# A change to a kernel

A Trainium2 kernel in raw Bass. Each change is traced through the code before it is run; then its result is given, and at the end why.

## The inputs

The reference program's inputs, by name, type and shape:

~~~text
x: float32 [8, 256, 128]
ctx_1024: float32 [8, 256, 128]
mask_B_ik0: int32 [8]
mask_BxS2_bk0: bool [8, 256]
L0_attn_q_w: float32 [128, 128]
L0_attn_k_w: float32 [128, 128]
L0_attn_v_w: float32 [128, 128]
L0_attn_o_w: float32 [128, 128]
L0_attn_q_b: float32 [128]
L0_attn_k_b: float32 [128]
L0_attn_v_b: float32 [128]
L0_attn_o_b: float32 [128]
L0_attn_ln_q_g: float32 [128]
L0_attn_ln_q_b: float32 [128]
L0_attn_ln_k_g: float32 [128]
L0_attn_ln_k_b: float32 [128]
L0_attn_ln_v_g: float32 [128]
L0_attn_ln_v_b: float32 [128]
L0_attn_beta_param: float32 [16]
L0_xattn_wq: float32 [128, 128]
L0_xattn_bq: float32 [128]
L0_xattn_wk: float32 [128, 128]
L0_xattn_bk: float32 [128]
L0_xattn_wv: float32 [128, 128]
L0_xattn_bv: float32 [128]
L0_xattn_wo: float32 [128, 128]
L0_xattn_bo: float32 [128]
L0_xattn_pos_bias: float32 [256, 256]
L0_xattn_gamma: float32 [128]
L0_xattn_beta: float32 [128]
L0_xattn_w1: float32 [128, 512]
L0_xattn_b1: float32 [512]
L0_xattn_w2: float32 [512, 128]
L0_xattn_b2: float32 [128]
L0_ffn_router_w: float32 [8, 128]
L0_ffn_rg: float32 [8, 128, 512]
L0_ffn_ru: float32 [8, 128, 512]
L0_ffn_rd: float32 [8, 512, 128]
L0_ffn_sg: float32 [128, 1024]
L0_ffn_su: float32 [128, 1024]
L0_ffn_sd: float32 [1024, 128]
L1_attn_q_w: float32 [128, 128]
L1_attn_k_w: float32 [128, 128]
L1_attn_v_w: float32 [128, 128]
L1_attn_conv_q_w: float32 [128, 4]
L1_attn_conv_k_w: float32 [128, 4]
L1_attn_conv_v_w: float32 [128, 4]
L1_attn_b_w: float32 [128, 8]
L1_attn_mix_w: float32 [128, 8]
L1_attn_mix_b: float32 [8]
L1_attn_mix_bias: float32 [8]
L1_attn_o_norm_w: float32 [16]
L1_attn_o_w: float32 [128, 128]
L1_xattn_w_q: float32 [1024, 128]
L1_xattn_b_q: float32 [1024]
L1_xattn_w_k: float32 [1024, 128]
L1_xattn_b_k: float32 [1024]
L1_xattn_w_v: float32 [1024, 128]
L1_xattn_b_v: float32 [1024]
L1_xattn_w_o: float32 [128, 1024]
L1_xattn_b_o: float32 [128]
L1_ffn_gate_w: float32 [8, 128]
L1_ffn_gate_b: float32 [8]
L1_ffn_w1: float32 [8, 128, 256]
L1_ffn_b1: float32 [8, 256]
L1_ffn_w2: float32 [8, 256, 128]
L1_ffn_b2: float32 [8, 128]
L2_attn_slope_rate: float32 [8, 1, 1]
L2_attn_qkvu_w: float32 [512, 128]
L2_attn_qkvu_b: float32 [512]
L2_attn_out_w: float32 [128, 128]
L2_attn_out_b: float32 [128]
L2_attn_theta: float32 [8, 1, 16]
L2_xattn_rms_scale: float32 [128]
L2_xattn_q_w: float32 [4, 128, 32]
L2_xattn_kv_w: float32 [2, 1, 128, 32]
L2_xattn_out_w: float32 [4, 32, 128]
L2_ffn_clip_x: float32 [1]
L2_ffn_clip_down: float32 [1]
L2_ffn_w_gate: float32 [352, 128]
L2_ffn_w_up: float32 [352, 128]
L2_ffn_w_down: float32 [128, 352]
L3_attn_Wq: float32 [128, 128]
L3_attn_bq: float32 [128]
L3_attn_Wk: float32 [128, 128]
L3_attn_bk: float32 [128]
L3_attn_Wv: float32 [128, 128]
L3_attn_bv: float32 [128]
L3_attn_Wo: float32 [128, 128]
L3_attn_bo: float32 [128]
L3_xattn_Wq: float32 [128, 128]
L3_xattn_bq: float32 [128]
L3_xattn_Wk: float32 [128, 128]
L3_xattn_bk: float32 [128]
L3_xattn_Wv: float32 [128, 128]
L3_xattn_bv: float32 [128]
L3_xattn_Wo: float32 [128, 128]
L3_xattn_bo: float32 [128]
L3_ffn_in_proj_w: float32 [384, 128]
L3_ffn_in_proj_b: float32 [384]
L3_ffn_out_proj_w: float32 [128, 128]
L3_ffn_out_proj_b: float32 [128]
L3_ffn_ln1_g: float32 [128]
L3_ffn_ln1_b: float32 [128]
L3_ffn_ln2_g: float32 [128]
L3_ffn_ln2_b: float32 [128]
L3_ffn_wg: float32 [128, 8]
L3_ffn_w1: float32 [8, 128, 512]
L3_ffn_b1: float32 [8, 512]
L3_ffn_w2: float32 [8, 512, 128]
L3_ffn_b2: float32 [8, 128]
~~~

## The kernel

This version passes the check below. Parts that the changes do not touch are left out, as marked.

~~~python
import numpy as np
import concourse.bass as bass
from concourse import mybir
F32 = mybir.dt.float32
BF16 = mybir.dt.bfloat16
I32 = mybir.dt.int32
U8 = mybir.dt.uint8
U32 = mybir.dt.uint32
ACT = mybir.ActivationFunctionType
ALU = mybir.AluOpType
AX = mybir.AxisListType
P = 128
B, S = 8, 256
N = B * S
CH = 512
# ... lines 16 to 23 left out
        self.sem = nc.alloc_semaphore(name)
# ... lines 25 to 31 left out
        self.eng, self.sem, self.n = eng, sem, 0
# ... lines 33 to 47 left out
class Core:
    SIGNALS = [
# ... lines 50 to 52 left out
        "qk_ready", "qk_taken", "v_ready", "v_taken", "out_added", "mixed_ready", "mixed_taken", "out_turned",
        "out_copied", "out_product", "aux_pe", "aux_v", "aux_s", "aux_p", "aux_pe2", "aux_v2", "aux_s2", "aux_pe3",
# ... lines 55 to 67 left out
    def __init__(self, nc, slots, packs):
# ... lines 69 to 89 left out
        self.psum = nc.alloc_psum_tensor("psum", [P, 8, CH], F32)
# ... lines 91 to 93 left out
        self.T = nc.alloc_sbuf_tensor("tiles", [P, 4, N], F32)
# ... lines 95 to 118 left out
        self.core, self.off = core, 0
# ... lines 120 to 149 left out
        srcs, ws, bias, res = waiting_output(c)
        project_stage(c, [(srcs, ws, bias, None, c.X, res)])
def norm_stage(c, src, dst, eps, centre=True, gain=None, shift=None, times=None, grow=1.0, before=None, add=None,
# ... lines 153 to 196 left out
    with nc.Block() as block:
        @block.tensor
        def _(pe):
# ... lines 200 to 240 left out
            def follow(i):
# ... lines 242 to 248 left out
                for j, job in enumerate(jobs):
# ... lines 250 to 254 left out
                    elif job_banks[s] == 5:
# ... lines 256 to 276 left out
        def _(dve):
# ... lines 278 to 319 left out
            for s, (i, j) in enumerate(steps):
# ... lines 321 to 325 left out
                elif by_vector[s]:
# ... lines 327 to 462 left out
    c.product_taken.advance(ns)
    c.product_taken_v.advance(nv)
def attention_stage(c, H, dh, q_src, k_src, v_src, wq, bq, wk, bk, wv, bv, wo, bo, scale=1.0,
                    head_scale=None, mask=None, prepare_mask=None, mask_words=0, shared_kv=False, top=0,
                    residual2=None, skip_max=False, still_values=False, causal=False, ready_qk=False):
    nc = c.nc
    nt = len(wq)
    per_tile = H // nt
    pitch = P // per_tile
    gpt = per_tile // 2
    NG = H // 2
    vg = P // (2 * dh)
    vw = dh if shared_kv else P
    U = 4
    rows = 32 if dh < 32 else dh
    TURN = 3
    MIX = 3 if skip_max else 4
    COPY = MIX + 1
    OUT = COPY + 1 if ready_qk else COPY
    SQ = max(8 // NG, 2)
    W = SQ * NG
    NIT = B // SQ
    VR = {1: 8, 2: 4}.get(vg, 2)
    ve = P if skip_max else dh
    nvh = vw // dh
    a = Arena(c)
    qb, kb = a.take(2, S), a.take(2, S)
    vsb = a.take(2, S)
    vb = a.take(VR, 2, nvh * ve)
    probs = None if skip_max else a.take(2, U, S)
    raw = a.take(2, U, S) if (mask or top) else None
    rest = a.take(2, U, S) if top else None
    turned = a.take(2, 2, 2, S)
    otok = a.take(2, 2, P)
    oT = a.take(2, S)
    rowmax, nbias = a.take(2, U), a.take(2, U)
    top8 = a.take(2, U, max(top // 8, 1), 8)
    sums, rest_sums, kept_sums, rsum = a.take(4, U), a.take(4, U), a.take(4, U), a.take(4, U)
    mb = a.take(mask_words) if mask_words else None
    gate = a.take(1)
    ident = c.w("identity")
    def bank(i):
        return c.psum[:, i, :]
    def pair(g):
        return c.psum[:, 2 * (g % 2):2 * (g % 2) + 2, :]
    def scores(g):
        return pair(g).rearrange("p a (q k) -> p (a q) k", k=S)
    def turn(head):
        return bank(4 + head).rearrange("p (n x) -> p n x", x=P)
    tiles = [(q, kt) for kt in range(2) for q in range(2) if not causal or q >= kt]
    turned_words = len(tiles) * P
    mixed = None if still_values else c.psum[:, 6, 0:U * ve].rearrange("p (u d) -> p u d", d=ve)
    held = c.psum[:, 6, S:2 * S]
    beside_scores = causal and still_values
    def value_place(g):
        if beside_scores:
            return c.psum[:, 2 * ((g - 1) % 2):2 * ((g - 1) % 2) + 2, P:P + vw]
        place = c.psum[:, 7, S:2 * S] if ready_qk else c.psum[:, 6, :]
        return place[:, 0:2 * vw].rearrange("p (t v) -> p t v", t=2)
    def seen(u):
        return P if causal and u % 2 == 0 else S
    def turned_tiles(k, head):
        return turned[:, k % 2, head].rearrange("p t s -> p (t s)")[:, 0:turned_words]
    def starts_tile(g):
        return g % gpt == 0
    def starts_values(g):
        return g % (NG if shared_kv else vg) == 0
    def ends_output(g):
        return g % vg == vg - 1
    def sequence_rows(x, it, g, base, lo, n):
        return x[base:base + rows, bass.ds(seq_of(it, g) * S + lo, n)]
    def values(g):
        return vb[:, (g // (NG if shared_kv else vg)) % VR]
    per = {"q": W // gpt, "v": W // (NG if shared_kv else vg), "o": W // vg, "g": W, "b": SQ}
    def after(sig, kind, it, n):
        return sig.base + it * per[kind] + n + 1
    def queries_taken(it, g):
        return c.qk_taken.base + it * 2 * per["q"] + 2 * tile_n(g) + 2
    def mix_taken(it, g):
        if still_values:
            return c.out_copied, after(c.out_copied, "o", it, (g + 1) // vg - 1)
        return c.mixed_taken, after(c.mixed_taken, "g", it, g)
    TAIL = OUT + 1
    tile_n = lambda g: g // gpt
    val_n = lambda g: g // (NG if shared_kv else vg)
    out_n = lambda g: g // vg
    seq_of = lambda it, g: it * SQ + g // NG
    def engine(eng, step, chain=None):
        def steps(it, first, lo, hi):
            for t in range(lo, hi):
                step(it, t, lambda g: g < W and (g >= 0 or not first))
            if chain is not None:
                chain.clear()
        steps(0, True, 0, W)
        if ready_qk:
            for it in range(1, NIT):
                steps(it, False, 0, W)
        else:
            with eng.Fori(1, NIT) as it:
                steps(it, False, 0, W)
        steps(NIT - 1, False, W, W + TAIL)
    with nc.Block() as block:
        @block.gpsimd
        def _(pool):
            def step(it, t, ok):
                if t < W and t % NG == 0:
                    if ok(t - 2 * NG):
                        pool.wait_ge(c.v_ready.sem, after(c.v_ready, "v", it, val_n(t - NG) - 1))
                    sequence = v_src[:, bass.ds(seq_of(it, t) * S, S)]
                    nc.gpsimd.tensor_copy(vsb[:, (t // NG) % 2], sequence).then_inc(c.staged.sem, 1)
                g = t - 2
                if still_values and ok(g):
# ... lines 575 to 584 left out
                    nc.gpsimd.tensor_tensor(probs[:, g % 2], probs[:, g % 2], rest[:, g % 2], ALU.subtract) \
                        .then_inc(c.probs_picked.sem, 1)
            if residual2 is not None:
                nc.gpsimd.tensor_tensor(c.X[:, :], c.X[:, :], residual2[:, :], ALU.add).then_inc(c.aux_p.sem, 1)
            engine(pool, step)
        @block.tensor
        def _(pe):
            def make_values(it, g):
                if g % NG == 0:
                    pe.wait_ge(c.staged.sem, after(c.staged, "b", it, g // NG))
                lo = 0 if shared_kv else g % NG // vg * P
                for kt in range(2):
                    mm = nc.tensor.matmul(value_place(g)[:, kt, :], vsb[:, (g // NG) % 2, kt * P:(kt + 1) * P],
                                          wv[:, lo:lo + vw], start=True, stop=True)
                mm.then_inc(c.v_ready.sem, 1)
            def step(it, t, ok):
                g = t - 1
                if beside_scores and ok(t - 2):
                    pe.wait_ge(c.v_taken.sem, after(c.v_taken, "v", it, val_n(min(t, W + 1) - 2)))
                if ok(g):
                    if starts_tile(g) and not ready_qk:
                        pe.wait_ge(c.qk_taken.sem, queries_taken(it, g))
                    if ok(g - 2):
                        pe.wait_ge(c.probs_ready.sem, after(c.probs_ready, "g", it, g - 2))
                    hs = g % NG * 2
                    for u in range(U):
                        h = hs + u // 2
                        base = (h % per_tile) * pitch
                        half = slice((u % 2) * P, (u % 2 + 1) * P)
                        if ready_qk:
                            mm = nc.tensor.matmul(scores(g)[:, u, :], sequence_rows(q_src, it, g, base, half.start, P),
                                                  sequence_rows(k_src, it, g, base, 0, S), start=True, stop=True,
                                                  tile_position=(base, 0))
                            continue
                        q = qb[base:base + rows, tile_n(g) % 2, :]
                        k = kb[base:base + rows, tile_n(g) % 2, :]
                        lhs, rhs = (k[:, half], q) if skip_max else (q[:, half], k)
                        mm = nc.tensor.matmul(scores(g)[:, u, 0:seen(u)], lhs, rhs[:, 0:seen(u)], start=True, stop=True,
                                              tile_position=(base, 0))
                    mm.then_inc(c.scores_ready.sem, 1)
                g = t
                if g < W and beside_scores:
                    make_values(it, g)
                if g < W and starts_tile(g) and not ready_qk:
                    if ok(g - MIX - 1):
                        sig, count = mix_taken(it, g - MIX - 1)
                        pe.wait_ge(sig.sem, count)
                    if ok(g - 1) and ok(val_n(g - 1)) and not beside_scores:
                        pe.wait_ge(c.v_taken.sem, after(c.v_taken, "v", it, val_n(g - 1)))
                    i = g % NG // gpt
                    src = bass.ds(seq_of(it, g) * S, S)
                    nc.tensor.matmul(bank(6)[:, 0:S], wk[i], k_src[:, src], start=True, stop=True) \
                        .then_inc(c.qk_ready.sem, 1)
                    if ok(g - OUT - 1):
                        pe.wait_ge(c.out_added.sem, after(c.out_added, "o", it, (g - OUT) // vg - 1))
                    if ok(g - gpt):
                        pe.wait_ge(c.qk_taken.sem, queries_taken(it, g - gpt))
                    nc.tensor.matmul(bank(7)[:, 0:S], wq[i], q_src[:, src], start=True, stop=True) \
                        .then_inc(c.qk_ready.sem, 1)
                k3 = t - TURN
                turns = ok(k3) and not skip_max
                def turn_head(head):
                    for q, kt in tiles:
                        mm = nc.tensor.transpose(turn(head)[:, tiles.index((q, kt)), :],
                                                 probs[:, k3 % 2, 2 * head + q, kt * P:(kt + 1) * P], ident)
                    mm.then_inc(c.probs_turned.sem, 1)
                if turns:
                    ready = c.probs_picked if top or still_values else c.probs_ready
                    pe.wait_ge(ready.sem, after(ready, "g", it, k3))
                    if ok(k3 - 1):
                        pe.wait_ge(c.turned_copied_s.sem, after(c.turned_copied_s, "g", it, k3 - 1))
                    turn_head(0)
                if g < W and starts_values(g) and not beside_scores:
                    if not ready_qk:
                        pe.wait_ge(c.qk_taken.sem, queries_taken(it, g) - 1)
                    elif ok(g - NG):
                        pe.wait_ge(c.v_taken.sem, after(c.v_taken, "v", it, val_n(g - NG)))
                        if ok(g - OUT - 1):
                            pe.wait_ge(c.out_added.sem, after(c.out_added, "o", it, out_n(g - OUT - 1)))
                    make_values(it, g)
                o = t - OUT
                out = ok(o) and ends_output(o)
                if out and not still_values:
                    if g < W and starts_tile(g):
                        pe.wait_ge(c.qk_taken.sem, queries_taken(it, g))
                    elif ok(o - vg):
                        pe.wait_ge(c.out_added.sem, after(c.out_added, "o", it, out_n(o) - 1))
                    pe.wait_ge(c.mixed_taken.sem, after(c.mixed_taken, "g", it, o))
                    for qt in range(2):
                        mm = nc.tensor.transpose(bank(7)[:, qt * P:(qt + 1) * P], otok[:, out_n(o) % 2, qt, :], ident)
                    mm.then_inc(c.out_turned.sem, 1)
                if turns:
# ... lines 677 to 682 stand in the diff
                        pe.wait_ge(c.probs_ready.sem, after(c.probs_ready, "g", it, m))
                    else:
                        pe.wait_ge(c.turned_copied.sem, after(c.turned_copied, "g", it, m))
                        pe.wait_ge(c.turned_copied_s.sem, after(c.turned_copied_s, "g", it, m))
                    if ready_qk:
                        pe.wait_ge(c.v_taken.sem, after(c.v_taken, "v", it, val_n(m)))
                        if m % vg == 0 and ok(m - 1):
                            pe.wait_ge(c.out_copied.sem, after(c.out_copied, "o", it, out_n(m - 1)))
                    elif g < W and starts_values(g) and not beside_scores:
                        pe.wait_ge(c.v_taken.sem, after(c.v_taken, "v", it, val_n(g)))
                    elif g < W and starts_tile(g):
                        pe.wait_ge(c.qk_taken.sem, queries_taken(it, g) - 1)
                    elif ok(m - 1):
                        sig, count = mix_taken(it, m - 1)
                        pe.wait_ge(sig.sem, count)
                    if beside_scores:
                        pe.wait_ge(c.v_taken.sem, after(c.v_taken, "v", it, val_n(m)))
                    v = values(m)
                    if still_values:
                        for kt in range(2):
                            for head in range(2):
                                at = (m % vg * 2 + head) * dh
                                lo = 0 if shared_kv else head * dh
                                q0 = P if causal and kt else 0
                                mm = nc.tensor.matmul(held[at:at + dh, q0:], v[:, kt, lo:lo + dh],
                                                      turned_tiles(m, head)[:, kt * S:kt * S + S - q0], start=(kt == 0),
                                                      stop=(kt == 1), tile_position=(0, at))
                    for u in range(0 if still_values else U):
                        lo = 0 if shared_kv else ((m % vg) * 2 + u // 2) * ve
                        for kt in range(2):
# ... lines 713 to 731 stand in the diff
            def step(it, t, ok):
                o = t - COPY
                if still_values and ok(o) and ends_output(o):
                    act.wait_ge(c.mixed_ready.sem, after(c.mixed_ready, "g", it, o))
                    if ok(o - 2 * vg):
                        act.wait_ge(c.out_product.sem, after(c.out_product, "o", it, out_n(o) - 2))
                    nc.scalar.copy(oT[:, out_n(o) % 2, :], held).then_inc(c.out_copied.sem, 1)
                g = t
                if g < W and starts_tile(g) and not ready_qk:
                    i = g % NG // gpt
                    for n, (dst, b, src) in enumerate(((kb, bk, 6), (qb, bq, 7))):
                        act.wait_ge(c.qk_ready.sem, c.qk_ready.base + it * 2 * per["q"] + 2 * tile_n(g) + n + 1)
                        nc.scalar.activation(dst[:, tile_n(g) % 2, :], bank(src)[:, 0:S], ACT.Identity,
                                             bias=0.0 if b is None else b[:, i:i + 1]).then_inc(c.qk_taken.sem, 1)
                k = t - TURN
                if ok(k) and not skip_max:
                    act.wait_ge(c.probs_turned.sem, c.probs_turned.base + it * 2 * W + 2 * k + 1)
                    if ok(k - 2):
                        act.wait_ge(c.mixed_ready.sem, after(c.mixed_ready, "g", it, k - 2))
                    nc.scalar.copy(turned_tiles(k, 0), bank(4)[:, 0:turned_words]) \
                        .then_inc(c.turned_copied_s.sem, 1)
                o = t - OUT
                if ok(o) and ends_output(o) and not still_values:
                    act.wait_ge(c.out_turned.sem, after(c.out_turned, "o", it, out_n(o)))
                    nc.scalar.copy(oT[:, out_n(o) % 2, :], bank(7)[:, 0:S]).then_inc(c.out_copied.sem, 1)
                if ok(k) and top:
                    act.wait_ge(c.probs_turned.sem, c.probs_turned.base + it * 2 * W + 2 * k + 2)
                    nc.scalar.copy(turned[:, k % 2, 1].rearrange("p t s -> p (t s)"), bank(5)) \
                        .then_inc(c.turned_copied.sem, 1)
                g = t - 1
                if ok(g) and skip_max:
                    act.wait_ge(c.scores_ready.sem, after(c.scores_ready, "g", it, g))
                    if ok(g - 2):
                        act.wait_ge(c.mixed_ready.sem, after(c.mixed_ready, "g", it, g - 2))
                    for head in range(2):
                        h = g % NG * 2 + head
                        ins = nc.scalar.activation(turned[:, g % 2, head].rearrange("p t s -> p (t s)"),
                                                   pair(g)[:, head, :], ACT.Exp, scale=head_scale[:, h:h + 1])
                    ins.then_inc(c.probs_ready.sem, 1)
                elif ok(g):
                    act.wait_ge(c.scores_max.sem, after(c.scores_max, "g", it, g))
                    if ok(g - 2):
                        act.wait_ge(c.probs_turned.sem, c.probs_turned.base + it * 2 * W + 2 * (g - 1))
                    for u in range(U):
                        src = raw[:, g % 2, u, 0:seen(u)] if mask else scores(g)[:, u, :]
                        ins = nc.scalar.activation(probs[:, g % 2, u, 0:seen(u)], src, ACT.Exp,
                                                   bias=nbias[:, g % 2, u:u + 1], scale=scale,
                                                   accum_out=sums[:, g % 4, u:u + 1])
                        if top:
                            ins = nc.scalar.activation(rest[:, g % 2, u, :], raw[:, g % 2, u, :], ACT.Exp,
                                                       bias=nbias[:, g % 2, u:u + 1], scale=scale,
# ... lines 783 to 786 left out
        def _(dve):
            chain = Chain(dve, c.vector_chain)
            def maxima(it, g):
                s = g % 2
                dve.wait_ge(c.scores_ready.sem, after(c.scores_ready, "g", it, g))
                if beside_scores and g + 1 < W:
                    dve.wait_ge(c.v_ready.sem, after(c.v_ready, "v", it, val_n(g + 1)))
# ... lines 794 to 819 left out
            def step(it, t, ok):
                g = t - 1
                if ok(g):
                    if prepare_mask is not None and g % NG == 0:
                        prepare_mask(nc, dve, chain, seq_of(it, g), mb)
                    if not skip_max:
                        maxima(it, g)
                g = t
                if g < W and starts_values(g):
                    dve.wait_ge(c.v_ready.sem, after(c.v_ready, "v", it, val_n(g)))
                    dst = values(g).rearrange("p t (h e) -> p t h e", e=ve)[:, :, :, 0:dh]
                    src = value_place(g).rearrange("p t (h e) -> p t h e", e=dh)
                    if bv is None:
                        ins = nc.vector.tensor_copy(dst, src)
                    else:
                        lo = g % NG // vg * P
                        b = bv[:, lo:lo + vw].rearrange("p (h e) -> p h e", e=dh).unsqueeze(1)
                        ins = nc.vector.tensor_tensor(dst, src, b.broadcast_to([P, 2, nvh, dh]), ALU.add)
                    ins.then_inc(c.v_taken.sem, 1)
                k = t - 2
                if ok(k) and still_values:
                    dve.wait_ge(c.probs_ready.sem, after(c.probs_ready, "g", it, k))
                    nc.vector.reciprocal(rsum[:, k % 4, :], sums[:, k % 4, :]).then_inc(c.sums_inverted.sem, 1)
                k = t - TURN
                if ok(k) and still_values:
                    dve.wait_ge(c.probs_turned.sem, c.probs_turned.base + it * 2 * W + 2 * k + 2)
                    if ok(k - 2):
                        dve.wait_ge(c.mixed_ready.sem, after(c.mixed_ready, "g", it, k - 2))
                    nc.vector.tensor_copy(turned_tiles(k, 1), bank(5)[:, 0:turned_words]) \
                        .then_inc(c.turned_copied.sem, 1)
                elif ok(k) and not skip_max:
                    dve.wait_ge(c.probs_ready.sem, after(c.probs_ready, "g", it, k))
                    total = sums[:, k % 4, :]
                    if top:
                        chain.link(nc.vector.tensor_tensor(kept_sums[:, k % 4, :], total, rest_sums[:, k % 4, :],
                                                           ALU.subtract))
                        total = kept_sums[:, k % 4, :]
                    chain.step(nc.vector.reciprocal(rsum[:, k % 4, :], total))
                    if not top:
                        dve.wait_ge(c.probs_turned.sem, c.probs_turned.base + it * 2 * W + 2 * k + 2)
                        if ok(k - 2):
                            dve.wait_ge(c.mixed_ready.sem, after(c.mixed_ready, "g", it, k - 2))
                        nc.vector.tensor_copy(turned[:, k % 2, 1].rearrange("p t s -> p (t s)"), bank(5)) \
                            .then_inc(c.turned_copied.sem, 1)
                m = t - MIX
                if ok(m) and not still_values:
                    dve.wait_ge(c.mixed_ready.sem, after(c.mixed_ready, "g", it, m))
                    if skip_max:
                        chain.link(nc.vector.reciprocal(rsum[:, m % 4, :].unsqueeze(2), mixed[:, :, dh:dh + 1]))
                    lo = m % vg * 2 * dh
                    dst = otok[:, out_n(m) % 2, :, lo:lo + 2 * dh].rearrange("p q (h d) -> p h q d", d=dh)
                    inv = rsum[:, m % 4, :].rearrange("p (h q) -> p h q", q=2).unsqueeze(3)
                    nc.vector.tensor_tensor(dst, mixed.rearrange("p (h q) d -> p h q d", q=2)[:, :, :, 0:dh],
                                            inv.broadcast_to([P, 2, 2, dh]), ALU.mult) \
                        .then_inc(c.mixed_taken.sem, 1)
                o = t - OUT
                if ok(o) and ends_output(o):
                    dve.wait_ge(c.out_product.sem, after(c.out_product, "o", it, out_n(o)))
                    xs = c.X[:, bass.ds(seq_of(it, o) * S, S)]
                    bias = 0.0 if bo is None or o % NG >= vg else bo
                    nc.vector.scalar_tensor_tensor(xs, bank(7)[:, 0:S], bias, xs, ALU.add, ALU.add) \
                        .then_inc(c.out_added.sem, 1)
            if skip_max:
                chain.link(nc.vector.memset(vb, 1.0))
            if residual2 is not None:
                dve.wait_ge(c.aux_p.sem, c.aux_p.at(1))
            engine(dve, step, chain)
    c.aux_p.advance(int(residual2 is not None))
    groups, outs = B * NG, B * NG // vg
    tiles_taken = 0 if ready_qk else 2 * groups // gpt
    for s, n in ((c.staged, B), (c.qk_ready, tiles_taken), (c.qk_taken, tiles_taken),
                 (c.v_ready, B * per["v"] // SQ), (c.v_taken, B * per["v"] // SQ), (c.scores_ready, groups),
                 (c.scores_max, 0 if skip_max else groups), (c.probs_ready, groups),
                 (c.probs_picked, groups if top or still_values else 0),
                 (c.sums_inverted, groups if still_values else 0), (c.probs_turned, 0 if skip_max else 2 * groups),
                 (c.turned_copied, 0 if skip_max else groups), (c.turned_copied_s, 0 if skip_max else groups),
                 (c.mixed_ready, groups), (c.mixed_taken, 0 if still_values else groups),
                 (c.out_turned, 0 if still_values else outs), (c.out_copied, outs),
                 (c.out_product, outs), (c.out_added, outs)):
        s.advance(n)
def clear_buffers(c):
    nc = c.nc
    zeros = c.T[:, 1, :]
    _, values = banded_heads_buffers(c)
    with nc.Block() as block:
        @block.gpsimd
        def _(pool):
            nc.gpsimd.memset(zeros, 0.0).then_inc(c.zeros_made.sem, 1)
        @block.vector
        def _(dve):
            nc.vector.memset(values, 0.0).then_inc(c.aux_v.sem, 1)
            dve.wait_ge(c.aux_v.sem, c.aux_v.at(1))
            nc.vector.memset(values.rearrange("p b t h e -> p (b t h) e")[:, :, 8:9], 1.0)
        @block.sync
        def _(sp):
            sp.wait_ge(c.zeros_made.sem, c.zeros_made.at(1))
            for j in range(2):
                rows = c.choice_rows[j * N:(j + 1) * N, :].rearrange("(p r) x -> p (r x)", p=P)
                sp.dma_start(rows, zeros).then_inc(c.slots_cleared.sem, 16)
    c.zeros_made.advance(1)
    c.aux_v.advance(1)
    c.slots_cleared.advance(32)
def banded_heads_buffers(c):
    top = c.work_words
    banded = c.work[:, top - 4 * N:top].rearrange("p (t x) -> p t x", x=N)
    values = c.work[:, top - 5 * N:top - 4 * N].rearrange("p (b t h e) -> p b t h e", b=2, t=2, e=32)
    return banded, values
def layer0_attention(c):
    nc = c.nc
    start_loads(c, [pack_load(c, c.big_loaded, "L0"), pack_load(c, c.loaded_ahead, "L0f", c.packs["L0"])])
    n2 = c.T[:, 3, :]
    norm_stage(c, c.X, n2, "eps55", grow=1.0 + 1e-5, also=(c.HN, "eps5"))
    loads_done(c, c.slots_cleared)
    loads_done(c, c.big_loaded)
    banded, values = banded_heads_buffers(c)
# ... lines 935 to 939 left out
    otok, oT = a.take(2, 2, P), a.take(2, S)
# ... lines 941 to 949 left out
    wq, wk, wv, wo, bo = (c.w("L0a_" + s) for s in ("wq", "wk", "wv", "wo", "bo"))
# ... lines 951 to 958 left out
    with nc.Block() as block:
# ... lines 960 to 969 left out
        def _(pe):
# ... lines 971 to 1018 left out
            def new_values(b):
                if b >= 2:
                    pe.wait_ge(c.out_added.sem, c.out_added.at(b - 1))
                if b == 0:
                    pe.wait_ge(c.rows_normed.sem, c.rows_normed.at(2 * NC))
                if b == 1:
                    pe.wait_ge(c.v_taken.sem, c.v_taken.at(1))
# ... lines 1026 to 1029 left out
            def mix(s):
                b, tg = s // TG, s % TG
                pe.wait_ge(c.probs_ready.sem, c.probs_ready.at(2 * s + 2))
                if tg == 0:
                    pe.wait_ge(c.v_taken.sem, c.v_taken.at(b + 1))
# ... lines 1035 to 1045 left out
            def pick(b):
                pe.wait_ge(c.mixed_taken.sem, c.mixed_taken.at(TG * (b + 1)))
                pe.wait_ge(c.v_taken.sem, c.v_taken.at(min(b + 2, B)))
# ... lines 1049 to 1059 left out
            def project(b):
                pe.wait_ge(c.out_copied.sem, c.out_copied.at(b + 1))
                nc.tensor.matmul(c.psum[:, 7, 0:S], wo, oT[:, b % 2, :], start=True, stop=True) \
                    .then_inc(c.out_product.sem, 1)
# ... lines 1064 to 1104 left out
        def _(dve):
# ... lines 1106 to 1136 left out
            def take_values(b):
# ... lines 1138 to 1140 left out
                v.tensor_tensor(values[:, b % 2, :, :, 0:8],
                                c.psum[:, 7, 0:S].rearrange("p (t h e) -> p t h e", t=2, e=8),
                                bias_v.rearrange("p (h e) -> p h e", e=8).unsqueeze(1).broadcast_to([P, 2, 16, 8]),
                                ALU.add).then_inc(c.v_taken.sem, 1)
            for s in range(STEPS + 4):
# ... lines 1146 to 1164 left out
                if tg == 2:
                    dve.wait_ge(c.out_turned.sem, c.out_turned.at(b))
                    v.tensor_copy(oT[:, (b - 1) % 2, :], c.psum[:, 7, 0:S]).then_inc(c.out_copied.sem, 1)
                if tg == 3:
                    dve.wait_ge(c.out_product.sem, c.out_product.at(b))
                    x = c.X[:, (b - 1) * S:b * S]
                    v.scalar_tensor_tensor(x, c.psum[:, 7, 0:S], bo, x, ALU.add, ALU.add).then_inc(c.out_added.sem, 1)
            chain.clear()
    for s, n in ((c.rows_normed, 2 * NC), (c.scores_ready, 2 * STEPS), (c.banded_by_scalar, TG),
# ... lines 1174 to 1176 left out
                 (c.v_ready, B), (c.v_taken, B), (c.mixed_ready, STEPS), (c.mixed_taken, STEPS), (c.heads_picked, B),
                 (c.heads_scaled, B), (c.out_turned, B), (c.out_copied, B), (c.out_product, B), (c.out_added, B),
# ... lines 1179 to 1329 left out
def route_stage(c, bias, w_b, a, mode, capacity=None, w_t=None):
# ... lines 1331 to 1333 left out
    before = a.take(NT, E)
# ... lines 1335 to 1438 left out
def expert_stage(c, src, experts, w_b, a, out_bias=None, w_t=None):
# ... lines 1440 to 1455 left out
    with nc.Block() as block:
# ... lines 1457 to 1460 left out
        def _(pe):
            with pe.Fori(0, NC) as i:
# ... lines 1463 to 1490 left out
                if out_bias is not None:
                    pe.wait_ge(c.aux_p.sem, c.aux_p.at(NC))
                    pe.wait_ge(c.out_added.sem, c.out_added.base + i)
# ... lines 1494 to 1514 left out
        def _(dve):
            chain = Chain(dve, c.vector_chain)
            with dve.Fori(0, NC) as i:
# ... lines 1518 to 1550 left out
                xs = c.X[:, bass.ds(i * CH, CH)]
                chain.link(nc.vector.tensor_tensor(xs, xs, acc, ALU.add))
                chain.clear()
                if out_bias is not None:
                    dve.wait_ge(c.product_ready.sem, c.product_ready.base + i + 1)
                    nc.vector.tensor_tensor(xs, xs, c.psum[:, 7, :], ALU.add).then_inc(c.out_added.sem, 1)
# ... lines 1557 to 1561 left out
    if out_bias is not None:
        c.product_ready.advance(NC)
        c.out_added.advance(NC)
def layer0_experts(c):
    nc = c.nc
    CAP = int(1.25 * N / E)
    SLOTS = E * CAP
    GROUPS = -(-CAP // P)
    HIGH = GROUPS * E
# ... lines 1571 to 1579 left out
    xs, xe = a.take(HIGH, P), a.take(SLOTS)
# ... lines 1581 to 1603 left out
    spare = xs.rearrange("p s x -> p (s x)")
# ... lines 1605 to 1636 left out
    with nc.Block() as block:
# ... lines 1638 to 1648 left out
        def _(pool):
            def fetch(e):
                for k, (_, size) in enumerate(M):
                    h = GROUPS * e + k
                    nc.gpsimd.indirect_dma_start(xs[0:size, h, :], None, c.token_rows,
# ... lines 1654 to 1677 left out
        def _(pe):
# ... lines 1679 to 1698 left out
            def turn_slots(e):
# ... lines 1700 to 1702 left out
                for k, (lo, size) in enumerate(M):
                    mm = nc.tensor.transpose(c.psum[:, 6 + e % 2, lo:lo + size], xs[0:size, GROUPS * e + k, :],
# ... lines 1705 to 1944 left out
    def bank(n):
        return c.psum[:, n, :].rearrange("p (k x) -> p k x", x=P)
# ... lines 1947 to 2060 left out
    def bank(n):
        return c.psum[:, n, :].rearrange("p (k x) -> p k x", x=P)
# ... lines 2063 to 2268 left out
def delta_outputs(c, k, q_odd, q_even, U, padded, masks, probs, oT, inv_q, gates, vt, o_t, squares, sums):
    nc = c.nc
    H, D = 8, 16
# ... lines 2272 to 2288 left out
    with nc.Block() as block:
        @block.tensor
        def _(pe):
# ... lines 2292 to 2315 left out
            def mix(n):
# ... lines 2317 to 2322 left out
                if e == 0 and b >= 2:
                    pe.wait_ge(c.out_copied.sem, c.out_copied.at(b - 1))
# ... lines 2325 to 2331 left out
            def turn(b):
                pe.wait_ge(c.out_copied.sem, c.out_copied.at(b + 1))
                if b >= 1:
                    pe.wait_ge(c.heads_scaled.sem, c.heads_scaled.at(b))
                for t in range(2):
                    mm = nc.tensor.transpose(turned[:, t, :], oT[:, b % 2, t * P:(t + 1) * P], ident)
# ... lines 2338 to 2351 left out
        def _(act):
# ... lines 2353 to 2360 left out
            for b in range(B + 2):
                if b < B:
# ... lines 2363 to 2365 left out
                    nc.scalar.copy(oT[:, b % 2, :], mixed(b)).then_inc(c.out_copied.sem, 1)
# ... lines 2367 to 2405 left out
    for s, n in ((c.updates_moved, 4), (c.updates_placed, 4), (c.scores_ready, 2 * len(units)),
                 (c.scores_masked, 2 * len(units)),
                 (c.mixed_ready, len(units)), (c.out_copied, B), (c.out_turned, B), (c.heads_scaled, B), (c.gated, B),
                 (c.squared, B), (c.norms_summed, B)):
        s.advance(n)
def delta_finish(c, o_t, sums, inv, o_f, weighted):
    nc = c.nc
    H, D = 8, 16
# ... lines 2414 to 2416 left out
    bank = [c.psum[:, j, :].rearrange("p (g t r s) -> p g t r s", g=2, t=2, s=32) for j in range(4)]
# ... lines 2418 to 2472 left out
def conv_tokens(c, q, k, v, taps, kt, vt, gates, lengths, inv, sizes):
    nc = c.nc
    H = 8
# ... lines 2476 to 2488 left out
    def bank(n):
        return c.psum[:, n % 6, :].rearrange("p (k x) -> p k x", x=P)
# ... lines 2491 to 2498 left out
    with nc.Block() as block:
# ... lines 2500 to 2533 left out
        def _(dve):
            chain = Chain(dve, c.vector_chain)
            vec = nc.vector
            def convolve(n):
                x, w, y = tensors[n], taps[n], acc[n]
                K = w.shape[1]
                xs = x.rearrange("p (b s) -> p b s", s=S)
                ys = y.rearrange("p (b s) -> p b s", s=S)
                chain.link(vec.tensor_scalar(y, x, w[:, K - 1:K], None, ALU.mult))
                for back in range(1, K):
                    ins = vec.scalar_tensor_tensor(ys[:, :, back:], xs[:, :, 0:S - back], w[:, K - 1 - back:K - back],
# ... lines 2545 to 2608 left out
def layer1_attention(c):
# ... lines 2610 to 2629 left out
    oT = words(at + 3328, 2, S)
# ... lines 2631 to 2643 left out
    delta_scan(c, kt, w_f, values, state, kept, base, known, U, q, q_even, oT[:, 0, :])
    sums = lengths[:, 0:P]
    delta_outputs(c, k, q, q_even, U, padded, masks, probs, oT, inv[:, P:2 * P], gates, vt, kt,
# ... lines 2647 to 2649 left out
def layer1_cross(c):
# ... lines 2651 to 2653 left out
    wq, wk, wo = c.w("L1x_wq"), c.w("L1x_wk"), c.w("L1x_wo")
# ... lines 2655 to 2659 left out
    attention_stage(c, 16, 64, c.HN, c.CT, c.T[:, 3, :], [wq[:, t, :] for t in range(8)], c.w("L1x_bq"),
                    [wk[:, t, :] for t in range(8)], c.w("L1x_bk"), c.w("L1x_wv"), c.w("L1x_bv"),
                    [wo[:, t, :] for t in range(8)], c.w("L1x_bo"), scale=1.0 / 8.0,
                    mask=lambda mb, qt: mb[:, qt * S:(qt + 1) * S], prepare_mask=prepare, mask_words=3 * S,
                    still_values=True, causal=True)
# ... lines 2665 to 2673 left out
def rotary_projection(c, jobs, trig, scratch, decay, factor):
    nc = c.nc
    H, D = 8, 16
# ... lines 2677 to 2749 left out
def layer2_attention(c):
    nc = c.nc
    H, D = 8, 16
# ... lines 2753 to 2790 left out
    with nc.Block() as block:
        @block.tensor
        def _(pe):
# ... lines 2794 to 2819 left out
            def make_states(b):
                pe.wait_ge(c.v_taken.sem, c.v_taken.at(b + 1))
# ... lines 2822 to 2827 left out
            def mix(b):
                pe.wait_ge(c.scores_masked.sem, c.scores_masked.at(2 * b + 2))
                pe.wait_ge(c.states_scaled.sem, c.states_scaled.at(b + 1))
                if b >= 2:
                    pe.wait_ge(c.out_copied.sem, c.out_copied.at(b - 1))
# ... lines 2833 to 2856 left out
        def _(act):
# ... lines 2858 to 2863 left out
            for b in range(B):
# ... lines 2865 to 2867 left out
                nc.scalar.copy(q0[:, b * S:(b + 1) * S], out(b)).then_inc(c.out_copied.sem, 1)
        @block.vector
        def _(dve):
            v = nc.vector
            def take_values(b):
# ... lines 2873 to 2878 left out
                ins.then_inc(c.v_taken.sem, 1)
# ... lines 2880 to 2909 left out
    for s, n in ((c.rotated, B), (c.scores_ready, 2 * B), (c.scores_masked, 2 * B), (c.keys_turned, B), (c.keys_kept, B),
                 (c.v_ready, B), (c.v_taken, B), (c.states_made, B), (c.states_scaled, B), (c.mixed_ready, B),
                 (c.out_copied, B), (c.zeros_made, 1)):
# ... lines 2913 to 2917 left out
def layer2_cross(c):
# ... lines 2919 to 2940 left out
    attention_stage(c, 4, 32, q, k, c.T[:, 3, :], [ident], None, [ident], None,
                    c.w("L2x_wv"), None, [c.w("L2x_wo")], None, scale=float(32 ** -0.5),
                    mask=lambda mb, qt: mb, prepare_mask=prepare, mask_words=S, shared_kv=True, still_values=True, ready_qk=True)
# ... lines 2944 to 2985 left out
def layer2_mlp(c):
# ... lines 2987 to 3002 left out
    amax, xs, part, warm = a.take(4), a.take(4), a.take(3, CH), a.take(1)
# ... lines 3004 to 3018 left out
    with nc.Block() as block:
        @block.tensor
        def _(pe):
# ... lines 3022 to 3044 left out
            def down(i):
# ... lines 3046 to 3049 left out
                mm.then_inc(c.out_product.sem, 1)
# ... lines 3051 to 3112 left out
        def _(dve):
# ... lines 3114 to 3120 left out
            def add_output(i):
                dve.wait_ge(c.out_product.sem, c.out_product.at(i + 1))
# ... lines 3123 to 3127 left out
            chain.link(v.tensor_tensor(xs[:, 1:2], amax[:, 1:2], sigm[:, 0:1], ALU.mult))
            chain.link(v.tensor_scalar(xs[:, 0:1], xs[:, 1:2], float(1.0 / 127.0), None, ALU.mult))
            chain.link(v.reciprocal(xs[:, 1:2], xs[:, 0:1]))
            for i in range(NC):
                chain.link(v.tensor_scalar(tmp[:, ch[i]], c.HN[:, ch[i]], xs[:, 1:2], MAGIC, ALU.mult, ALU.add))
                v.tensor_scalar(tmp[:, ch[i]], tmp[:, ch[i]], MAGIC + 127.0, MAGIC - 128.0, ALU.min, ALU.max) \
                    .then_inc(c.rows_ready.sem, 1)
                if i == 0:
                    v.tensor_scalar(ws[:, 0:6], ws[:, 0:6], xs[:, 0:1], None, ALU.mult).then_inc(c.scales_ready.sem, 1)
# ... lines 3137 to 3148 left out
            chain.link(v.tensor_tensor(xs[:, 2:3], amax[:, 3:4], sigm[:, 1:2], ALU.mult))
            chain.link(v.tensor_scalar(xs[:, 3:4], xs[:, 2:3], float(1.0 / 127.0), None, ALU.mult))
            chain.link(v.reciprocal(xs[:, 2:3], xs[:, 3:4]))
            chain.link(v.tensor_scalar(ws[:, 7:8], ws[:, 6:7], xs[:, 3:4], None, ALU.mult))
            for i in range(NC):
                for t in range(3):
                    h = hidden[t][0:rows[t], ch[i]]
                    chain.link(v.tensor_scalar(h, h, xs[0:rows[t], 2:3], MAGIC, ALU.mult, ALU.add))
# ... lines 3157 to 3161 left out
    for s, n in ((c.rows_ready, NC), (c.rows_copied, NC), (c.scales_ready, 1), (c.gate_ready, NU),
                 (c.gates_ready, NU), (c.hidden_by_vector, NU), (c.tokens_kept_v, NU), (c.tokens_kept_s, NU),
                 (c.out_product, NC), (c.scores_max, 2), (c.keep_ready, 2), (c.softened, 1), (c.copied, 1),
                 (c.columns_turned, 1), (c.columns_kept_s, 1), (c.experts_joined, 2), (c.biases_placed, 1), (c.zeros_made, 1)):
        s.advance(n)
def topk_attention(c):
    nc = c.nc
    H, D, K, U = 16, 8, 32, 4
    SCALE = float(D ** -0.5)
    NG, GROUPS, TILES = H // 2, B * H // 2, B * H // 4
# ... lines 3172 to 3177 left out
    update = a.take(2, S)
# ... lines 3179 to 3184 left out
    wq, bq, wk, bk, wo = (c.w(f"L3a_{n}") for n in ("wq", "bq", "wk", "bk", "wo"))
    def bank(i):
        return c.psum[:, i, :]
# ... lines 3188 to 3200 left out
    with nc.Block() as block:
        @block.tensor
        def _(pe):
            def project(tile):
# ... lines 3205 to 3207 left out
                if tile:
                    pe.wait_ge(c.qk_taken.sem, c.qk_taken.at(tile))
# ... lines 3210 to 3214 left out
            def score(n):
                tile = n // 2
                if n % 2 == 0:
                    pe.wait_ge(c.qk_taken.sem, c.qk_taken.at(tile + 1))
# ... lines 3219 to 3226 left out
            def make_values(n):
                if n == 3:
                    pe.wait_ge(c.v_taken.sem, c.v_taken.at(1))
# ... lines 3230 to 3234 left out
            def mix(n):
                b, tile = n // NG, n // 2
# ... lines 3237 to 3239 left out
                if n == 0:
                    pe.wait_ge(c.v_taken.sem, c.v_taken.at(4))
                if n % 2 == 0 and tile >= 1:
                    pe.wait_ge(c.out_copied.sem, c.out_copied.at(tile))
                for kt in range(2):
                    for head in range(2):
                        at, lo = (n % 2 * 2 + head) * 32, (n % NG * 2 + head) * D
# ... lines 3247 to 3250 left out
            def put_out(b, lo, hi):
                pe.wait_ge(c.out_copied.sem, c.out_copied.at(4 * b + hi))
                pe.wait_ge(c.qk_taken.sem, c.qk_taken.at(min(4 * b + 7, TILES)))
                for j in range(lo, hi):
                    mm = nc.tensor.matmul(bank(7)[:, 0:S], wo[:, j, :], attended[:, b % 2, j, :], start=(j == 0),
                                          stop=(j == 3))
                if hi == 4:
                    mm.then_inc(c.out_product.sem, 1)
            def turn(n):
                pe.wait_ge(c.probs_picked.sem, c.probs_picked.at(n + 1))
                if n == 0:
                    pe.wait_ge(c.v_taken.sem, c.v_taken.at(4))
# ... lines 3263 to 3274 left out
            def project_context(n, t):
                pe.wait_ge(c.qk_taken.sem, c.qk_taken.at(t // 2 + 2))
                if t > 10:
                    pe.wait_ge(c.outputs_kept.sem, c.outputs_kept.at((t - 11) // NG + 1))
# ... lines 3279 to 3291 left out
            for t in range(GROUPS + 3):
# ... lines 3293 to 3300 left out
                if t >= 10 and (t - 10) % NG == 0:
                    put_out((t - 10) // NG, 3 if t == GROUPS + 2 else 0, 4)
# ... lines 3303 to 3309 left out
        def _(act):
            ch = Chain(act, c.scalar_chain)
            def take_queries(tile):
# ... lines 3313 to 3316 left out
                nc.scalar.activation(qb[:, tile % 2, :], bank(7)[:, S:2 * S], ACT.Identity,
                                     bias=bq[:, tile % 4:tile % 4 + 1]).then_inc(c.qk_taken.sem, 1)
# ... lines 3319 to 3343 left out
            def take_heads(tile):
                b = tile // 4
                act.wait_ge(c.mixed_ready.sem, c.mixed_ready.at(2 * tile + 2))
                if b >= 2 and tile % 4 == 0:
                    act.wait_ge(c.out_product.sem, c.out_product.at(b - 1))
                nc.scalar.copy(attended[:, b % 2, tile % 4, :], held(tile)).then_inc(c.out_copied.sem, 1)
            def take_output(b):
                act.wait_ge(c.out_product.sem, c.out_product.at(b + 1))
                if b >= 2:
                    act.wait_ge(c.out_added.sem, c.out_added.at(b - 1))
# ... lines 3354 to 3360 left out
            for t in range(GROUPS + 4):
# ... lines 3362 to 3371 left out
                if t >= 10 and (t - 10) % NG == 0 and t < GROUPS + 2:
                    take_output((t - 10) // NG)
# ... lines 3374 to 3377 left out
        def _(dve):
# ... lines 3379 to 3392 left out
            def take_values(n):
                dve.wait_ge(c.v_ready.sem, c.v_ready.at(n + 1))
                dst = values[:, 4 * n:4 * n + 4, :]
                v.tensor_tensor(dst, value_bank(n).rearrange("p (t f) -> p t f", f=P),
                                c.w("L3a_bv").unsqueeze(1).broadcast_to([P, 4, P]), ALU.add).then_inc(c.v_taken.sem, 1)
            for n in range(GROUPS):
# ... lines 3399 to 3410 left out
                if n == 0:
                    for i in range(3):
                        take_values(i)
                    dve.wait_ge(c.v_taken.sem, c.v_taken.at(3))
# ... lines 3415 to 3417 left out
                if n % NG == NG - 1:
# ... lines 3419 to 3435 left out
            dve.wait_ge(c.out_product.sem, c.out_product.at(B))
# ... lines 3437 to 3440 left out
        def _(pool):
# ... lines 3442 to 3450 left out
            def add(b):
                pool.wait_ge(c.outputs_kept.sem, c.outputs_kept.at(b + 1))
                seq = sequence(b)
                g.tensor_tensor(c.X[:, seq], c.X[:, seq], update[:, b % 2, :], ALU.add).then_inc(c.out_added.sem, 1)
# ... lines 3455 to 3463 left out
            for t in range(GROUPS + 3):
# ... lines 3465 to 3468 left out
                if t >= 11 and (t - 11) % NG == 0:
                    add((t - 11) // NG)
            ch.clear()
    for s, n in ((c.qk_ready, TILES), (c.qk_taken, TILES), (c.scores_ready, GROUPS), (c.v_ready, 4), (c.v_taken, 4),
                 (c.turned_copied, GROUPS), (c.mixed_ready, GROUPS), (c.out_copied, TILES), (c.out_product, B),
                 (c.probs_turned, GROUPS + 1), (c.scores_max, GROUPS), (c.kept_summed, GROUPS),
                 (c.probs_ready, GROUPS + U - 1), (c.outputs_kept, B - 1), (c.sums_inverted, GROUPS),
                 (c.probs_picked, GROUPS + 1), (c.out_added, B - 1), (c.turned_copied_s, 1),
# ... lines 3477 to 3481 left out
def layer3_cross(c):
    nc = c.nc
    H, D = 16, 8
# ... lines 3485 to 3488 left out
    SLOTS = 3
# ... lines 3490 to 3592 left out
def position_attention(c, q, k, v, w, bias, wo, bo, scale):
# ... lines 3594 to 3623 left out
    with nc.Block() as block:
        @block.tensor
        def _(pe):
# ... lines 3627 to 3651 left out
            def mix(l):
# ... lines 3653 to 3655 left out
                for i in range(4):
                    mm = nc.tensor.matmul(mixed(l), wo, folded[:, l % 2, i * S:(i + 1) * S], start=(i == 0), stop=(i == 3))
# ... lines 3658 to 3759 left out
    w, bias = c.w("L3f_win"), c.w("L3f_bin")
# ... lines 3761 to 3766 left out
    both, b_row = joined_experts(c)
# ... lines 3768 to 3849 left out
def lay_out(a):
# ... lines 3851 to 3906 left out
    nothing = np.zeros(8, np.float32)
# ... lines 3908 to 3921 left out
    after = np.arange(S)[None, :] > np.arange(S)[:, None]
# ... lines 3923 to 3937 left out
    w, bias = a["L2_attn_qkvu_w"].reshape(4, P, P), a["L2_attn_qkvu_b"].reshape(4, P)
# ... lines 3939 to 3977 left out
    for sub, name in (("a", "attn"), ("x", "xattn")):
        L.add("L3", f"L3{sub}_wv", a[f"L3_{name}_Wv"].T)
        L.add("L3", f"L3{sub}_bv", everywhere(a[f"L3_{name}_bv"]))
        wo = a[f"L3_{name}_Wo"].T
        L.add("L3", f"L3{sub}_wo", padded_heads(wo.T).transpose(2, 1, 0) if sub == "a" else wo)
# ... lines 3983 to 4045 left out
~~~

## The check

Each version is built for the chip and then run in the instruction-level simulator with its race detector on. The run must end, and the outputs must be finite and agree with the reference within bounds. A version can fail by a data race, a semaphore race, a deadlock, NaN or inf, wrong values, a read of memory that it has not written, or a refusal by the build. The simulator fills memory that was never written with NaN and refuses most reads of bytes that still belong to an earlier tile.

## Change 1, to the kernel above

~~~diff
--- before.py
+++ after.py
@@ -677,6 +677,21 @@
                     if ok(k3 - 1):
                         pe.wait_ge(c.turned_copied.sem, after(c.turned_copied, "g", it, k3 - 1))
                     turn_head(1)
+                def put_output():
+                    pe.wait_ge(c.out_copied.sem, after(c.out_copied, "o", it, out_n(o)))
+                    if still_values:
+                        if ready_qk:
+                            pe.wait_ge(c.v_taken.sem, after(c.v_taken, "v", it, val_n(min(g, W - 1))))
+                            if ok(o - vg):
+                                pe.wait_ge(c.out_added.sem, after(c.out_added, "o", it, out_n(o) - 1))
+                        elif g < W and starts_tile(g):
+                            pe.wait_ge(c.qk_taken.sem, queries_taken(it, g))
+                        elif ok(o - vg):
+                            pe.wait_ge(c.out_added.sem, after(c.out_added, "o", it, out_n(o) - 1))
+                    nc.tensor.matmul(bank(7)[:, 0:S], wo[o % NG // vg], oT[:, out_n(o) % 2, :],
+                                     start=True, stop=True).then_inc(c.out_product.sem, 1)
+                if out and still_values:
+                    put_output()
                 m = t - MIX
                 if ok(m):
                     if skip_max:
@@ -713,19 +728,8 @@
                             mm = nc.tensor.matmul(mixed[:, u, :], turned[:, m % 2, u // 2, kt, (u % 2) * P:(u % 2 + 1) * P],
                                                   v[:, kt, lo:lo + ve], start=(kt == 0), stop=(kt == 1))
                     mm.then_inc(c.mixed_ready.sem, 1)
-                if out:
-                    pe.wait_ge(c.out_copied.sem, after(c.out_copied, "o", it, out_n(o)))
-                    if still_values:
-                        if ready_qk:
-                            pe.wait_ge(c.v_taken.sem, after(c.v_taken, "v", it, val_n(min(g, W - 1))))
-                            if ok(o - vg):
-                                pe.wait_ge(c.out_added.sem, after(c.out_added, "o", it, out_n(o) - 1))
-                        elif g < W and starts_tile(g):
-                            pe.wait_ge(c.qk_taken.sem, queries_taken(it, g))
-                        elif ok(o - vg):
-                            pe.wait_ge(c.out_added.sem, after(c.out_added, "o", it, out_n(o) - 1))
-                    nc.tensor.matmul(bank(7)[:, 0:S], wo[o % NG // vg], oT[:, out_n(o) % 2, :],
-                                     start=True, stop=True).then_inc(c.out_product.sem, 1)
+                if out and not still_values:
+                    put_output()
             engine(pe, step)
         @block.scalar
         def _(act):
~~~

### Trace

1. Hunks.
 - Hunk 1 adds closure `put_output()` (waits `out_copied`, `v_taken`, `qk_taken`, `out_added`; writes bank 7 columns 0:S from `wo` and `oT`; increments `out_product`). It is called before the mix when `out and still_values`.
 - Hunk 2 removes the inline block after the mix and calls the closure there when `out and not still_values`.
 - No buffer, count or shape changes.

2. Names. `put_output` reads `it, g, o, ok` from `step`. The last assignment before it is `g = t`; `o = t - OUT` and `out` stand above the hunk. Nothing between definition and either call rebinds them, so `g` is still t. With `not still_values` the call follows the mix as before, with identical waits.

3. Shapes of the printed still_values calls.
 - `layer1_cross`: H=16, dh=64, nt=8, so gpt=1, NG=8, vg=1, SQ=2, W=16; MIX=4, COPY=OUT=5; `beside_scores` true.
 - `layer2_cross`: H=4, dh=32, nt=1, so gpt=2, NG=2, vg=2, SQ=4, W=8; OUT=6, `ready_qk`, shared_kv.

4. Does `out_copied(o)` need the mix now issued later? In layer1, t=5: o=0, m=1. ACT's copy of output 0 waits `mixed_ready` for group 0, which PE posted at t=4. It does not need mix 1. Its other wait, `out_product` for `out_n(o) - 2`, names a product of step t-2. At t=10: o=5, mix 5 came at t=9. At t=20: o=15, m=16 is not ok, so only the product runs. In layer2 out falls on odd t: t=7, o=1; ACT copied it at its step 6 after mix 1 at PE step 5. No cycle here.

5. The remaining waits in `put_output`, layer1. For g<16, `queries_taken(it, g)` is posted by ACT after both `qk_ready` increments, which PE issues earlier in the same step; ACT's preceding copy needs only step 4's items. For t=16..20 it waits `out_added` for o-1. DVE posts that in its step t-1 after `out_product(o-1)` from PE step t-1, `probs_turned` for t-4 (PE step t-1) and `mixed_ready` for t-6 (PE step t-2). All precede.

6. Layer2 waits. At t=7, `v_taken` for `val_n(7)`=3 belongs to values made at t=6; DVE posts it in step 6 after scores of group 5, issued at PE step 6. `out_added` is skipped for first output only; at t=9, o=3 it wants output 0, added in DVE step 7. In the tail `min(g, W - 1)` stays 7, value 3, already made. These close without the moved mix.

7. Bank 7 conflicts. Layer1: Q projection writes 0:S and ACT reads it; `qk_taken` orders that read before the product. DVE's earlier read of output o-1 is closed by the Q projection's `out_added` wait, count index `(g - OUT) // vg - 1` = o-1. Layer2: values at S:2S share the bank; the `v_taken` wait covers DVE's read, and `out_added` covers the preceding add. The next values, at even t, wait `out_n(g - OUT - 1)`: t=8 of a stream (t=0, it=1) gives g-7=-7, floor -4, output 0 of the prior iteration, whose product was at its step 7. Ordered.

8. Bank 6: did the mix get any protection from following a wait now moved? The mix keeps its own: layer1 `queries_taken - 1` for the K read, and K's projection waited `mix_taken(g-5)`, the copy of `held`; in the tail `mix_taken(m-1)`. Layer2 keeps `out_copied(out_n(m - 1))`. Waiting earlier on PE only adds order.

9. The subtler loss: `out_product(o)` formerly implied mix m complete, as the Trainium skill says matmuls start and complete in program order. Now it implies only mix m-1. Did any reader lean on that?
 - `turned` halves: ACT and DVE each wait `mixed_ready(k - 2)` directly.
 - `vb` layer1, VR=8: DVE at step t overwrites group t-8; it already waited `mixed_ready` for t-6 at step t-1.
 - `vb` layer2, VR=4: the slot's last reader is group t-7, also covered by t-6.
 - `oT`: two slots, guarded by `out_product` of out_n-2, the product's own read.
 - `held`: ACT waits `mixed_ready(o)` directly.
 Pool's lines are left out, but they act on groups t-2, whose `probs` are read by turns, not by this product or mix.

10. PE neighbours: before the product `turn_head(1)` writes bank 5; after it the mix writes bank 6. Neither shares bank 7, and the two-bank separation means no accumulation group is cut: the product stands before the first `start=(kt == 0)`. Operands are unchanged, hence legal.

11. Forecast: the riskiest access is the earlier write of bank 7, closed by `qk_taken` / `out_added` or `v_taken` inside the closure; the weakened `out_product` is covered by direct `mixed_ready` waits. No fault was found, so a pass is expected.

Verdict before the run: it passes the check (chance of passing: 94 in 100).

### Result

The version passed the check. It also gave the right result on a Trainium2 chip.

## Why change 1 passed

A near version failed with a data race:

~~~text
PsumBankConflict: PSUM bank conflict (core 0): Activation READ(psum) and the earlier PE WRITE(psum) both use PSUM bank 7, partitions 0-31, and nothing orders them: the earlier instruction is PE instruction #2636 and engine Activation is only synchronized with PE instructions through #2635.
Prior Instruction I-7446 :  PE Matmult wait:S[out_copied]>=17 out=[dt.float32@psum_set+3840:[[4096, 128], [1, 256]]] in=[dt.float32@work_set+10240:[[16896, 128], [1, 256]], dt.float32@big_weights_set+6235:[[15598, 128], [1, 128]]] start_tensor_calc=True stop_tensor_calc=True tile_size=(128, 128) tile_position=(0, 0)  update:S[out_product]++1
[cut]
~~~

From that version to this one (the hunks that bear on the fault; 3 others are left out):

~~~diff
--- before.py
+++ after.py
@@ -515,5 +515,4 @@
     held = c.psum[:, 6, S:2 * S]
     beside_scores = causal and still_values
-    output = c.psum[:, 7, S:2 * S] if beside_scores else c.psum[:, 7, 0:S]
     def value_place(g):
         if beside_scores:
@@ -637,5 +636,5 @@
                     nc.tensor.matmul(bank(6)[:, 0:S], wk[i], k_src[:, src], start=True, stop=True) \
                         .then_inc(c.qk_ready.sem, 1)
-                    if ok(g - OUT - 1) and not beside_scores:
+                    if ok(g - OUT - 1):
                         pe.wait_ge(c.out_added.sem, after(c.out_added, "o", it, (g - OUT) // vg - 1))
                     if ok(g - gpt):
@@ -643,12 +642,4 @@
                     nc.tensor.matmul(bank(7)[:, 0:S], wq[i], q_src[:, src], start=True, stop=True) \
                         .then_inc(c.qk_ready.sem, 1)
-                o = t - OUT
-                out = ok(o) and ends_output(o)
-                if out and beside_scores:
-                    pe.wait_ge(c.out_copied.sem, after(c.out_copied, "o", it, out_n(o)))
-                    if ok(o - vg):
-                        pe.wait_ge(c.out_added.sem, after(c.out_added, "o", it, out_n(o) - 1))
-                    nc.tensor.matmul(output, wo[o % NG // vg], oT[:, out_n(o) % 2, :],
-                                     start=True, stop=True).then_inc(c.out_product.sem, 1)
                 k3 = t - TURN
                 turns = ok(k3) and not skip_max
@@ -685,4 +678,19 @@
                         pe.wait_ge(c.turned_copied.sem, after(c.turned_copied, "g", it, k3 - 1))
                     turn_head(1)
+                def put_output():
+                    pe.wait_ge(c.out_copied.sem, after(c.out_copied, "o", it, out_n(o)))
+                    if still_values:
+                        if ready_qk:
+                            pe.wait_ge(c.v_taken.sem, after(c.v_taken, "v", it, val_n(min(g, W - 1))))
+                            if ok(o - vg):
+                                pe.wait_ge(c.out_added.sem, after(c.out_added, "o", it, out_n(o) - 1))
+                        elif g < W and starts_tile(g):
+                            pe.wait_ge(c.qk_taken.sem, queries_taken(it, g))
+                        elif ok(o - vg):
+                            pe.wait_ge(c.out_added.sem, after(c.out_added, "o", it, out_n(o) - 1))
+                    nc.tensor.matmul(bank(7)[:, 0:S], wo[o % NG // vg], oT[:, out_n(o) % 2, :],
+                                     start=True, stop=True).then_inc(c.out_product.sem, 1)
+                if out and still_values:
+                    put_output()
                 m = t - MIX
                 if ok(m):
~~~

The place that could break most easily is PSUM bank 7 in `layer1_cross`. There the query projection writes `bank(7)[:, 0:S]`, ACT reads it, and the output product writes the same bank. `put_output` keeps `pe.wait_ge(c.qk_taken.sem, queries_taken(it, g))` ahead of the product, so ACT's read ends first. The next projection waits for `out_added` of that output before rewriting the bank. Past the last projection, `put_output` waits for the previous `out_added`.

The near version sent the product to `c.psum[:, 7, S:2 * S]`, right after the query projection, waiting only for `out_copied` and the previous `out_added`. The message shows that write: `psum_set+3840` is 7*512+256, bank 7 at column S, after `wait:S[out_copied]>=17`. ACT is ordered with PE only through #2635. The matmul just before that product in the diff is the query projection, and the query copy is the only printed ACT read of bank 7 that `layer1_cross` runs; the ACT instruction itself is cut off in the message. Disjoint columns do not help: the Trainium skill's PSUM page guards by bank and quadrant, not address.

Issuing the product before the mix is harmless. The mix writes bank 6, and readers of its results, or of buffers it frees, wait on `mixed_ready`: ACT directly for `held`, ACT and DVE for `turned`, DVE before refilling `vb`.

The trace in hindsight. The forecast was right. Step 7 decided it: `qk_taken` before the product, `out_added` before the next projection. Step 9 closed the other real risk, that `out_product` no longer implies the current mix. Recounting gives OUT 5 and 6, W 16 and 8, `mixed_ready` through group t-6 before `vb` is refilled, and -7 floored to output -4, which is output 0 of the prior iteration. Step 9 leaves part of Pool's body unread because its lines are left out; Pool's printed staging copy acts on step t and waits on `v_ready`, which the change does not move. Step 6 relies on `maxima`, part of which is left out. The pass settles in the simulator that neither hides a cycle or race in this run; the chip run gave the right result.

To carry over. When a matmul moves earlier on PE, check that the wait on every other engine's read of its PSUM bank moves with it, even if the columns differ. Check too which buffers relied on its completion to imply the work it now overtakes.
